# A change to a kernel

A Trainium2 kernel in Tile for eight cores. Each change is traced through the code before it is run; then its result is given, and at the end why.

## The inputs

From the reference program:

~~~python
kernel_name = 'mk_macaron_d1_jaxref_r8_adf06d'
~~~

The reference program's inputs, by name, type and shape, before any split over the cores:

~~~text
L0_attn_x: bfloat16 [4, 512, 256]
L0_attn_wq: bfloat16 [2048, 256]
L0_attn_wk: bfloat16 [512, 256]
L0_attn_wv: bfloat16 [512, 256]
L0_attn_wo: bfloat16 [256, 2048]
L0_attn_key_weights: bfloat16 [16]
L0_ffn_router_w: bfloat16 [256, 8]
L0_ffn_router_b: bfloat16 [8]
L0_ffn_expert_w: bfloat16 [8, 256, 256]
L0_ffn_expert_b: bfloat16 [8, 256]
L0_ffn_proj_w: bfloat16 [256, 256]
L0_ffn_proj_b: bfloat16 [256]
L0_ffn_norm_w: bfloat16 [256]
~~~

## The kernel

This version passes the check below.

~~~python
import numpy as np
import ml_dtypes
from concourse import mybir, bass
from concourse.libnrt import PhysicalAddress, get_dma_mask_from_physical, logical_to_physical_core_id
from concourse.kernels.custom_comms.operand import DstId, remote_transfer
ALL = ("core_a", "core_b", "hbm")
BF = mybir.dt.bfloat16
F32 = mybir.dt.float32
U32 = mybir.dt.uint32
ACT = mybir.ActivationFunctionType
ALU = mybir.AluOpType
PE, POOL, SP = mybir.EngineType.PE, mybir.EngineType.Pool, mybir.EngineType.SP
S, D, E, HD, NH = 512, 256, 8, 128, 16
SCALE = HD ** -0.5
def input_shard_spec():
    return {
        "L0_attn_x": (("core_a", "core_b"), None, None),
        "L0_attn_wq": (ALL, None),
        "L0_attn_wk": (("core_a", "core_b"), "hbm"),
        "L0_attn_wv": (("core_a", "core_b"), "hbm"),
        "L0_attn_wo": (None, ALL),
        "L0_attn_key_weights": (ALL,),
    }
def _tables():
    half = HD // 2
    inv = 1.0 / 10000.0 ** (np.arange(half, dtype=np.float32) / half)
    t = np.zeros((2, 128, 640), np.float32)
    for p in range(2):
        tok = np.concatenate([128 * j + 64 * p + np.arange(64) for j in range(4)]).astype(np.float32)
        ang = inv[:, None] * tok[None, :]
        c, s = np.cos(ang), np.sin(ang)
        t[p, :64, 0:256] = c
        t[p, 64:, 0:256] = c
        t[p, :64, 256:512] = s
        t[p, 64:, 256:512] = -s
        tri = (np.arange(64)[:, None] <= np.arange(64)[None, :]).astype(np.float32)
        oth = np.full((64, 64), float(p), np.float32)
        t[p, :64, 512:576], t[p, 64:, 512:576] = tri, oth
        t[p, :64, 576:640], t[p, 64:, 576:640] = oth, tri
    return t.astype(ml_dtypes.bfloat16)
def _consts():
    c = np.zeros((128, 136), np.float32)
    c[:, :128] = np.eye(128)
    c[:, 128:] = np.arange(8)[None, :]
    return c.astype(ml_dtypes.bfloat16)
def _phys(lg, node):
    return logical_to_physical_core_id(lg, node, trn_type="TRN2")
NARMS = 128 if [_phys(i, 0) for i in range(128)] == [_phys(i, 1) for i in range(128)] else 512
def kernel(tc, ins, outs):
    nc = tc.nc
    x, out = ins["L0_attn_x"], outs[0]
    V, A, G, T, SY = nc.vector, nc.scalar, nc.gpsimd, nc.tensor, nc.sync
    tabs = nc.inline_tensor(_tables(), name="ropemask")
    cons = nc.inline_tensor(_consts(), name="consts")
    import contextlib
    with contextlib.ExitStack() as st:
        cp = st.enter_context(tc.sbuf_pool(name="const", bufs=1))
        wp = st.enter_context(tc.sbuf_pool(name="work", bufs=2))
        pp = st.enter_context(tc.psum_pool(name="ps", bufs=1))
        def sb(shape, dt, name):
            return cp.tile(shape, dt, name=name)
        def ps(tag, bufs, dt=F32, n=512):
            return pp.tile([128, n], dt, name=tag, tag=tag, bufs=bufs)
        pid = SY.partition_id()
        par = SY.snap(pid & 1)
        wqn = sb([128, 2, 256], BF, "wqn")
        wkvn = sb([128, 256], BF, "wkvn")
        won = sb([128, 2, 256], BF, "won")
        kwb = sb([128, 2], BF, "kwb")
        con = sb([128, 136], BF, "con")
        xin = sb([128, 2, 256], BF, "xin")
        ew = sb([128, 2, 8, 256], BF, "ew")
        pw = sb([128, 2, 256], BF, "pw")
        rw = sb([128, 2, 8], BF, "rw")
        nw = sb([128, 256], BF, "nw")
        tab = sb([128, 640], BF, "tab")
        ident = con[:, 0:128]
        iota = con[:, 128:136]
        warm = sb([128, 512], BF, "warm")
        V.memset(warm[:], 0.0)
        brow = sb([128, 2312], BF, "brow")
        V.memset(brow[:, 0:2048], 0.0)
        V.memset(brow[:, 2048:2312], 0.0)
        ones = sb([128, 128], BF, "ones")
        V.memset(ones[:], 1.0)
        eb, pb, rb = brow[:, 0:2048], brow[:, 2048:2304], brow[:, 2304:2312]
        mhalf = sb([128, 1], F32, "mhalf")
        V.memset(mhalf[:], -0.5)
        xv = x[0].rearrange("(q j s i) d -> s q j i d", q=2, j=2, s=2)
        ewv = ins["L0_ffn_expert_w"].rearrange("e (h k) f -> k h e f", k=128)
        for q in range(2):
            SY.dma_start(out=xin[:, q, :], in_=xv[bass.ds(par, 1), q].rearrange("o j i d -> (o j) i d"))
        A.dma_start(out=con[:], in_=cons[:, :])
        for ih in range(2):
            G.dma_start(out=ew[:, ih, 0:4, :], in_=ewv[:, ih, 0:4, :])
            SY.dma_start(out=ew[:, ih, 4:8, :], in_=ewv[:, ih, 4:8, :])
        A.dma_start(out=rw[:], in_=ins["L0_ffn_router_w"].rearrange("(h k) e -> k h e", k=128))
        A.dma_start(out=eb[0:1, :], in_=ins["L0_ffn_expert_b"][:, :].rearrange("e f -> (e f)").unsqueeze(0))
        A.dma_start(out=rb[0:1, :], in_=ins["L0_ffn_router_b"][:].unsqueeze(0))
        A.dma_start(out=pb[0:1, :], in_=ins["L0_ffn_proj_b"][:].unsqueeze(0))
        A.dma_start(out=wqn[:], in_=ins["L0_attn_wq"].rearrange("(h p) i -> p h i", p=128))
        A.dma_start(out=kwb[:], in_=ins["L0_attn_key_weights"][:].partition_broadcast(128))
        SY.dma_start(out=pw[:], in_=ins["L0_ffn_proj_w"].rearrange("(h k) f -> k h f", k=128))
        A.dma_start(out=wkvn[:, 0:128], in_=ins["L0_attn_wk"][:, :])
        SY.dma_start(out=wkvn[:, 128:256], in_=ins["L0_attn_wv"][:, :])
        A.dma_start(out=won[:], in_=ins["L0_attn_wo"].rearrange("(h p) i -> p h i", p=128))
        SY.dma_start(out=nw[:], in_=ins["L0_ffn_norm_w"][:].partition_broadcast(128))
        SY.dma_start(out=tab[:], in_=tabs[bass.ds(par, 1), :, :].rearrange("o p f -> (o p) f"))
        nwh = sb([128, 256], BF, "nwh")
        epsc = sb([128, 2], F32, "epsc")
        V.memset(epsc[:, 0:1], 1e-5)
        V.memset(epsc[:, 1:2], 1e-6)
        pmh = sb([128, 2], F32, "pmh")
        V.memset(pmh[:, 0:1], 0.5)
        V.memset(pmh[:, 1:2], -0.5)
        prime = sb([128, 1], F32, "prime")
        A.activation(out=prime[:], in_=mhalf[:], func=ACT.Silu)
        idrep = sb([128, 128, 8], BF, "idrep")
        V.tensor_copy(idrep[:], ident.unsqueeze(2).to_broadcast([128, 128, 8]))
        wmine = sb([128, 1280], BF, "wmine")
        wall = sb([128, 8, 1280], BF, "wall")
        KK = sb([128, 2, 2, 2, 64, 4], BF, "KK")
        VV = sb([128, 2, 2, 4, 129], BF, "VV")
        fin = sb([128, 2, 2, 4, 256], BF, "fin")
        fs = sb([128, 2, 256], BF, "fs")
        V.memset(VV[:, :, :, :, 128:129], 1.0)
        class LN:
            def __init__(self, xa, dst, tag):
                self.xa, self.dst, self.tag = xa, dst, tag
            def stats(self):
                tag = self.tag
                stt = wp.tile([128, 6], F32, name="st" + tag, tag="st")
                V.bn_stats(stt[:], self.xa)
                self.mv = wp.tile([128, 2], F32, name="mv" + tag, tag="mv")
                V.bn_aggr(self.mv[:], stt[:])
                self.rs = wp.tile([128, 1], F32, name="rs" + tag, tag="rs")
                ve = wp.tile([128, 1], F32, name="ve" + tag, tag="ve")
                G.tensor_tensor(out=ve[:], in0=self.mv[:, 1:2], in1=epsc[:, 0:1], op=ALU.add)
                G.tensor_tensor(out=self.rs[:], in0=ve[:], in1=mhalf[:], op=ALU.pow)
            def norm(self):
                self.xn = wp.tile([128, 256], BF, name="xn" + self.tag, tag="xn")
                V.tensor_scalar(out=self.xn[:], in0=self.xa, scalar1=self.mv[:, 0:1], scalar2=self.rs[:],
                                op0=ALU.subtract, op1=ALU.mult)
            def tr(self):
                pt = ps("t", 1, BF, 1024)
                for ih in range(2):
                    T.transpose(pt[:, ih * 128:ih * 128 + 128], self.xn[:, ih * 128:ih * 128 + 128], ident)
                V.tensor_copy(self.dst, pt[:, 0:256].rearrange("p (h t) -> p h t", h=2))
        class FFN:
            def __init__(self, xa, xo, tag, bank):
                self.xa, self.xo, self.tag, self.bank = xa, xo, tag, bank
                self.xnT = self.t("xT", [2, 128], BF)
                self.ln = LN(xa, self.xnT[:], tag)
                self.ph = {}
            def t(self, n, shape, dt=F32):
                return wp.tile([128] + shape, dt, name=n + self.tag, tag=n)
            def rt(self):
                t = self.t
                self.py = ps(self.bank, 1)
                pl = self.py[:, 256:264]
                for ih in range(2):
                    T.matmul(pl, lhsT=self.xnT[:, ih, :], rhs=rw[:, ih, :], start=ih == 0, stop=False)
                T.matmul(pl, lhsT=ones[:], rhs=rb[:], start=False, stop=True)
                mx, mi, df, th, lg = t("mx", [8]), t("mi", [8], U32), t("df", [1]), t("th", [1]), t("lg", [8])
                V.tensor_copy(lg[:], pl)
                V.max(out=mx[:], in_=lg[:])
                V.tensor_tensor(out=df[:], in0=mx[:, 0:1], in1=mx[:, 1:2], op=ALU.subtract)
                V.max_index(out=mi[:], in_max=mx[:], in_values=lg[:])
                A.activation(out=th[:], in_=df[:], func=ACT.Tanh, scale=0.5)
                self.mf = t("mf", [2])
                V.tensor_copy(self.mf[:], mi[:, 0:2])
                self.th = th
            def rt2(self):
                t = self.t
                w2, wa, we = t("w2", [2]), t("wa", [2, 8]), t("we", [8], BF)
                V.tensor_scalar(out=w2[:], in0=pmh[:], scalar1=self.th[:], scalar2=0.5, op0=ALU.mult, op1=ALU.add)
                for k in range(2):
                    V.tensor_scalar(out=wa[:, k, :], in0=iota, scalar1=self.mf[:, k:k + 1], scalar2=w2[:, k:k + 1],
                                    op0=ALU.is_equal, op1=ALU.mult)
                V.tensor_tensor(out=we[:], in0=wa[:, 0, :], in1=wa[:, 1, :], op=ALU.add)
                self.Dg = t("D", [128, 8], BF)
                V.tensor_tensor(out=self.Dg[:], in0=idrep[:], in1=we[:].unsqueeze(1).to_broadcast([128, 128, 8]), op=ALU.mult)
            def pre(self, u):
                self.ph[u] = ps("b", 3)
                T.matmul(self.ph[u][:], lhsT=ones[:], rhs=eb[:, 512 * u:512 * u + 512], start=True, stop=False)
            def h(self, u):
                if u == 0:
                    self.S = self.t("S", [8, 256], BF)
                if u not in self.ph:
                    self.pre(u)
                ph = self.ph[u]
                for ih in range(2):
                    T.matmul(ph[:], lhsT=self.xnT[:, ih, :], rhs=ew[:, ih, 2 * u:2 * u + 2, :], start=False, stop=ih == 1)
                A.activation(out=self.S[:, 2 * u:2 * u + 2, :], in_=ph[:].rearrange("p (e f) -> p e f", e=2), func=ACT.Silu)
            def y0(self):
                py = self.py
                T.matmul(py[:, 0:256], lhsT=ones[:], rhs=pb[:], start=True, stop=False)
                for ih in range(2):
                    T.matmul(py[:, ih * 128:ih * 128 + 128], lhsT=self.xnT[:, ih, :], rhs=ident, start=False, stop=False)
            def comb(self):
                pc = ps("b", 3)
                for fh in range(2):
                    for e in range(8):
                        T.matmul(pc[:, fh * 128:fh * 128 + 128], lhsT=self.S[:, e, fh * 128:fh * 128 + 128], rhs=self.Dg[:, :, e],
                                 start=e == 0, stop=e == 7)
                self.cT = self.t("cT", [256], BF)
                A.copy(out=self.cT[:], in_=pc[:, 0:256])
            def proj(self):
                t, py = self.t, self.py
                for fh in range(2):
                    T.matmul(py[:, 0:256], lhsT=self.cT[:, fh * 128:fh * 128 + 128], rhs=pw[:, fh, :], start=False, stop=fh == 1)
                sq, ss, ms, self.rr = t("sq", [256]), t("ss", [1]), t("ms", [1]), t("rr", [1])
                A.activation(out=sq[:], in_=py[:, 0:256], func=ACT.Square, scale=1.0 / 16, accum_out=ss[:])
                G.tensor_tensor(out=ms[:], in0=ss[:], in1=epsc[:, 1:2], op=ALU.add)
                G.tensor_tensor(out=self.rr[:], in0=ms[:], in1=mhalf[:], op=ALU.pow)
            def fin(self):
                yn = self.t("yn", [256])
                V.scalar_tensor_tensor(out=yn[:], in0=self.py[:, 0:256], scalar=self.rr[:], in1=nwh[:], op0=ALU.mult, op1=ALU.mult)
                V.tensor_tensor(out=self.xo, in0=yn[:], in1=self.xa, op=ALU.add)
        x1 = sb([128, 2, 256], F32, "x1")
        x2 = sb([128, 2, 256], F32, "x2")
        xT2 = [sb([128, 2, 128], BF, "xT2%d" % q) for q in range(2)]
        Qs = [sb([128, 16, 128], BF, "Q%d" % q) for q in range(2)]
        PTs = [[sb([128, 2 + 2 * q, 4, 128], BF, "PT%d%d" % (q, i)) for i in range(4)] for q in range(2)]
        wqs = sb([128, 2, 256], BF, "wqs")
        for q in range(2):
            for t in PTs[q]:
                V.memset(t[:, 2 * q + 1, :, 0:64], 0.0)
        def prep1():
            for h in range(2):
                V.tensor_scalar(out=wqs[:, h, :], in0=wqn[:, h, :], scalar1=kwb[:, h:h + 1], scalar2=None, op0=ALU.mult)
            pt = ps("v", 2, BF, 1024)
            for ih in range(2):
                for h in range(2):
                    T.transpose(pt[:, ih * 256 + h * 128:ih * 256 + h * 128 + 128], wqs[:, h, ih * 128:ih * 128 + 128], ident)
                T.transpose(pt[:, 512 + ih * 128:640 + ih * 128], wkvn[:, ih * 128:ih * 128 + 128], ident)
            A.copy(out=wmine[:, 0:768], in_=pt[:, 0:768])
        def prep2():
            pt = ps("v", 2, BF, 1024)
            for hh in range(2):
                for oh in range(2):
                    T.transpose(pt[:, hh * 256 + oh * 128:hh * 256 + oh * 128 + 128], won[:, oh, hh * 128:hh * 128 + 128], ident)
            A.copy(out=wmine[:, 768:1280], in_=pt[:, 0:512])
        def rope(dst, src, q, tag, off):
            ta = wp.tile([128, 4, 128], BF, name="ra" + tag, tag="ra" + tag[3:])
            tb = wp.tile([128, 4, 128], BF, name="rb" + tag, tag="rb" + tag[3:])
            C = tab[:, q * 128:q * 128 + 128].unsqueeze(1).to_broadcast([128, 4, 128])
            for lo, hi in ((64, 0), (0, 64)):
                Sn = tab[hi:hi + 64, 256 + q * 128:384 + q * 128].unsqueeze(1).to_broadcast([64, 4, 128])
                off.tensor_tensor(out=tb[lo:lo + 64, :, :], in0=src[hi:hi + 64], in1=Sn, op=ALU.mult)
            off.tensor_tensor(out=ta[:], in0=src, in1=C, op=ALU.mult)
            for d, ix in dst:
                off.tensor_tensor(out=d, in0=ix(ta), in1=ix(tb), op=ALU.add)
        def par_ix(e):
            return lambda t: t[:].rearrange("p g (e i) -> p e g i", e=2)[:, e]
        krs, qrs = {}, {}
        def kproj(q):
            kr = wp.tile([128, 4, 128], BF, name="kr%d" % q, tag="kr")
            pk = ps("b", 3)
            for g in range(4):
                for ih in range(2):
                    T.matmul(pk[:, g * 128:g * 128 + 128], lhsT=wall[:, 2 * g + ih, 512:640], rhs=xT2[q][:, ih, :],
                             start=ih == 0, stop=ih == 1)
            A.copy(out=kr[:], in_=pk[:].rearrange("p (g t) -> p g t", g=4))
            krs[q] = kr
        def krope(q):
            rope([(KK[:, q, e, e].rearrange("p i g -> p g i"), par_ix(e)) for e in range(2)], krs[q][:], q, "k%d" % q, V)
        def vproj(q):
            pv = ps("b", 3)
            for ih in range(2):
                T.matmul(pv[:], lhsT=xT2[q][:, ih, :],
                         rhs=wall[:].rearrange("p (g h) c -> p h g c", h=2)[:, ih, :, 640:768], start=ih == 0, stop=ih == 1)
            for e in range(2):
                A.copy(out=VV[64 * e:64 * e + 64, q, e, :, 0:128],
                       in_=pv[64 * e:64 * e + 64, :].rearrange("p (g d) -> p g d", g=4))
        def exchange(q):
            for arm in tc.SwitchCoreId([POOL], n=NARMS):
                me, pp_ = arm.pa.phys, _phys(arm.logical ^ 1, arm.node_id_4 & 1)
                pa = PhysicalAddress.from_phys(pp_)
                full = get_dma_mask_from_physical(me, pp_)
                engs = [e for e in range(16) if full >> e & 1]
                parts = [sum(1 << e for e in engs[i::4]) for i in range(4)]
                tr = [(KK[:, q, 0, 0], KK[:, q, 0, 1]), (KK[:, q, 1, 1], KK[:, q, 1, 0]),
                      (VV[0:64, q, 0], VV[64:128, q, 0]), (VV[64:128, q, 1], VV[0:64, q, 1])]
                cc.remote_dma_fused([
                    remote_transfer(dst_ids=[DstId(rid=pa.rid, pnc=pa.pnc)], dma_engine_mask=m, remote_sem=s_kv[q].sem, src=a, dst=b)
                    for m, (a, b) in zip(parts, tr)])
        def exwait(q):
            cc.wait_inc(s_kv[q], 16, acquire=[KK[:, q], VV[:, q]])
        def qproj(q, g):
            qr = wp.tile([128, 4, 128], BF, name="qr", tag="qr", bufs=8)
            pq = ps("b", 3)
            for k in range(4):
                h = 4 * g + k
                for ih in range(2):
                    T.matmul(pq[:, k * 128:k * 128 + 128],
                             lhsT=wall[:, h // 2, ih * 256 + (h % 2) * 128:ih * 256 + (h % 2) * 128 + 128],
                             rhs=xT2[q][:, ih, :], start=ih == 0, stop=ih == 1)
            A.copy(out=qr[:], in_=pq[:].rearrange("p (g t) -> p g t", g=4))
            qrs[q, g] = qr
        def qrope(q, g, E=V):
            rope([(Qs[q][:, 4 * g:4 * g + 4, :], lambda t: t[:])], qrs[q, g][:], q, "q%d%d" % (q, g) + ("p" if E is G else ""), E)
        class Attn:
            def __init__(self, q):
                self.q, self.nj, self.On, self.OT = q, 2 + 2 * q, {}, {}
            def S(self, g, js=None):
                q, nj = self.q, self.nj
                PT = PTs[q][g]
                for j in js or list(range(2 * q, nj)) + list(range(2 * q)):
                    c0 = 64 if j == nj - 1 else 0
                    w = 128 - c0
                    pS = ps("b", 3)
                    T.matmul(pS[:, 0:4 * w], lhsT=KK[:, j // 2, j % 2, :, :, g].rearrange("p s i -> p (s i)"),
                             rhs=Qs[q][:, 4 * g:4 * g + 4, c0:128], start=True, stop=True)
                    A.activation(out=PT[:, j, :, c0:128], in_=pS[:, 0:4 * w].rearrange("p (h t) -> p h t", h=4),
                                 func=ACT.Exp, scale=SCALE)
                    if j >= 2 * q:
                        m = tab[:, 512 + 64 * (j % 2):576 + 64 * (j % 2)].unsqueeze(1).to_broadcast([128, 4, 64])
                        (G if q else V).tensor_tensor(out=PT[:, j, :, c0:c0 + 64], in0=PT[:, j, :, c0:c0 + 64], in1=m, op=ALU.mult)
            def P(self, g, hs=(0, 1)):
                PT, nj = PTs[self.q][g], self.nj
                if 0 in hs:
                    self.On[g] = wp.tile([128, 4, 128], BF, name="On", tag="On")
                On = self.On[g]
                for h2 in hs:
                    pv = ps("v", 2)
                    for k in range(2):
                        h = 2 * h2 + k
                        for j in range(nj):
                            T.matmul(pv[:, k * 129:k * 129 + 129], lhsT=PT[:, j, h, :],
                                     rhs=VV[:, j // 2, j % 2, g, :], start=j == 0, stop=j == nj - 1)
                    pvv = pv[:, 0:258].rearrange("p (h d) -> p h d", h=2)
                    rc = wp.tile([128, 2], F32, name="rc", tag="rc")
                    V.reciprocal(rc[:], pvv[:, :, 128])
                    V.tensor_tensor(out=On[:, 2 * h2:2 * h2 + 2, :], in0=pvv[:, :, 0:128],
                                    in1=rc[:].unsqueeze(2).to_broadcast([128, 2, 128]), op=ALU.mult)
            def T(self, g):
                pt = ps("t", 1, BF, 1024)
                for h in range(4):
                    T.transpose(pt[:, h * 128:h * 128 + 128], self.On[g][:, h, :], ident)
                OT = self.OT[g] = wp.tile([128, 4, 128], BF, name="OT", tag="OT")
                A.copy(out=OT[:], in_=pt[:, 0:512].rearrange("p (h t) -> p h t", h=4))
            def W(self, g):
                if g == 0:
                    self.po = ps("o", 1)
                for h in range(4):
                    hg = 4 * g + h
                    T.matmul(self.po[:, 0:256], lhsT=self.OT[g][:, h, :],
                             rhs=wall[:, hg // 2, 768 + (hg % 2) * 256:1024 + (hg % 2) * 256],
                             start=hg == 0, stop=hg == 15)
                if g == 3:
                    V.tensor_tensor(out=x2[:, self.q, :], in0=self.po[:, 0:256], in1=x1[:, self.q, :], op=ALU.add)
        def send(q):
            for arm in tc.SwitchCoreId([POOL], n=NARMS):
                rank = arm.logical % 8
                node = arm.node_id_4 & 1
                me, p0 = arm.pa.phys, _phys(arm.logical - rank, node)
                pa = PhysicalAddress.from_phys(p0)
                full = get_dma_mask_from_physical(me, p0)
                engs = [e for e in range(16) if full >> e & 1]
                r64 = 64 * (rank & 1)
                cc.remote_dma_fused([remote_transfer(
                    dst_ids=[DstId(rid=pa.rid, pnc=pa.pnc)], dma_engine_mask=sum(1 << e for e in engs[s::2]),
                    remote_sem=(s_f0, s_f1)[q].sem, src=fs[64 * s:64 * s + 64, q, :],
                    dst=fin[r64:r64 + 64, q, s, rank // 2, :]) for s in range(2)])
        st.enter_context(tc.manual_schedule(engines={PE, POOL, mybir.EngineType.Activation, mybir.EngineType.DVE}))
        a = [FFN(xin[:, q, :], x1[:, q, :], "a%d" % q, "yo"[q]) for q in range(2)]
        k = [LN(x1[:, q, :], xT2[q][:], "k%d" % q) for q in range(2)]
        t0, t1 = Attn(0), Attn(1)
        def warmup(n):
            pw_ = ps("v", 2)
            for _ in range(n):
                T.matmul(pw_[:], lhsT=warm[:, 0:128], rhs=warm[:], start=True, stop=True)
        warmup(14)
        a[0].ln.stats(); a[1].ln.stats()
        a[0].ln.norm(); a[0].ln.tr(); a[1].ln.norm(); a[0].pre(0); a[0].pre(1); a[0].rt()
        a[0].h(0); a[0].h(1); a[1].ln.tr(); a[0].rt2(); a[0].h(2); a[0].h(3); prep1(); a[1].rt(); a[0].y0(); prep2()
        cc = st.enter_context(tc.collective(replica_groups=[list(range(8))],
                                            shared_outs=[wall[:], KK[:], VV[:], fin[:]], sems=5))
        s_w, s_k0, s_k1, s_f0, s_f1 = cc.sems
        s_kv = (s_k0, s_k1)
        inc = cc.remote_dma_broadcast_einops(wall[:], wmine[:], remote_sem=s_w, repeat="R p f -> S p R f")
        V.tensor_scalar(out=nwh[:], in0=nw[:], scalar1=0.5, scalar2=None, op0=ALU.mult)
        a[0].comb(); a[1].rt2(); a[1].h(0); a[0].proj(); a[1].h(1); a[0].fin(); k[0].stats(); a[1].h(2); a[1].h(3)
        a[1].y0(); k[0].norm(); a[1].comb(); k[0].tr(); a[1].proj()
        cc.wait_inc(s_w, inc, acquire=[wall[:]])
        kproj(0); vproj(0); a[1].fin(); k[1].stats(); krope(0); qproj(0, 0)
        exchange(0)
        qproj(0, 1); k[1].norm(); k[1].tr(); qrope(0, 0); qproj(0, 2); qproj(0, 3); qrope(0, 1); kproj(1); vproj(1)
        exwait(0)
        t0.S(0); krope(1)
        exchange(1)
        qproj(1, 2); qproj(1, 3); t0.S(1); qrope(0, 2); qrope(1, 2, G); qrope(1, 3, G); t0.P(0); qproj(1, 0); t0.S(2); qrope(0, 3)
        t0.T(0); t0.P(1); qproj(1, 1); t0.S(3); qrope(1, 0); t0.W(0); t0.T(1); t0.P(2); qrope(1, 1)
        exwait(1)
        t1.S(0, [2, 3]); t0.W(1); t0.T(2); t0.P(3); t1.S(0, [0, 1]); t0.W(2); t1.S(1, [2, 3]); t0.T(3); t1.S(1, [0])
        t1.P(0, [0]); t0.W(3); t1.S(1, [1]); t1.P(0, [1])
        c = [FFN(x2[:, q, :], fs[:, q, :], "c%d" % q, "y") for q in range(2)]
        c[0].ln.stats(); t1.S(2, [2]); t1.T(0); t1.P(1, [0]); t1.S(2, [3]); c[0].ln.norm(); c[0].ln.tr(); t1.P(1, [1])
        t1.S(2, [0]); c[0].rt(); t1.W(0); t1.S(2, [1])
        t1.S(3, [2]); t1.T(1); t1.P(2, [0]); t1.S(3, [3]); c[0].rt2(); t1.P(2, [1]); t1.S(3, [0]); t1.W(1); t1.S(3, [1])
        c[0].h(0); t1.T(2); c[0].h(1); t1.P(3, [0]); c[0].h(2); t1.P(3, [1]); c[0].h(3); t1.W(2); t1.T(3); c[0].y0(); c[0].comb()
        c[1].pre(0); c[0].proj(); c[1].pre(1); t1.W(3)
        c[1].ln.stats(); c[0].fin()
        send(0)
        c[1].pre(2); warmup(6); c[1].ln.norm(); c[1].ln.tr(); c[1].rt()
        c[1].h(0); c[1].rt2(); c[1].h(1); c[1].h(2); c[1].h(3); c[1].y0(); c[1].comb(); c[1].proj(); c[1].fin()
        send(1)
        ov = out.rearrange("b (j p) d -> j p b d", p=128)
        for arm in tc.SwitchCoreId([POOL, SP, mybir.EngineType.Activation], n=NARMS):
            if arm.logical % 8:
                continue
            node = arm.node_id_4 & 1
            tot = sum(bin(get_dma_mask_from_physical(_phys(arm.logical + r, node), arm.pa.phys)).count("1") for r in range(8))
            for q in range(2):
                cc.wait_inc((s_f0, s_f1)[q], tot, acquire=[fin[:, q]])
                for s in range(2):
                    (SY, A)[s].dma_start(out=ov[2 * q + s], in_=fin[:, q, s])
~~~

## The check

Each version is built for the chip and then run in the instruction-level simulator with its race detector on. The run must end, and the outputs must be finite and agree with the reference within bounds. A version can fail by a data race, a semaphore race, a deadlock, NaN or inf, wrong values, a read of memory that it has not written, or a refusal by the build. The simulator fills memory that was never written with NaN and refuses most reads of bytes that still belong to an earlier tile. Tile gives a tile its slot at its first write; tiles of one tag take their slots in the order in which the code first writes them, while other ready work may be reordered; a deadlock over slots is found when the kernel is built.

## Change 1, to the kernel above

~~~diff
--- before.py
+++ after.py
@@ -12,6 +12,7 @@
 PE, POOL, SP = mybir.EngineType.PE, mybir.EngineType.Pool, mybir.EngineType.SP
 S, D, E, HD, NH = 512, 256, 8, 128, 16
 SCALE = HD ** -0.5
+LO, HI, NGOOD = 1e-25, 1e25, 128
 def input_shard_spec():
     return {
         "L0_attn_x": (("core_a", "core_b"), None, None),
@@ -38,6 +39,15 @@
         t[p, :64, 512:576], t[p, 64:, 512:576] = tri, oth
         t[p, :64, 576:640], t[p, 64:, 576:640] = oth, tri
     return t.astype(ml_dtypes.bfloat16)
+def _addmask():
+    m = np.zeros((2, 128, 4, 128), np.float32)
+    for p in range(2):
+        tok = np.concatenate([64 * p + np.arange(64), 128 + 64 * p + np.arange(64)])
+        for e in range(2):
+            owner = (p, 1 - p) if e == 0 else (1 - p, p)
+            key = np.concatenate([128 * e + 64 * o + np.arange(64) for o in owner])
+            m[p, :, 2 + e, :] = np.where(key[None, :] > tok[:, None], -3e38, 0.0)
+    return m.reshape(2, 128, 512).astype(ml_dtypes.bfloat16)
 def _consts():
     c = np.zeros((128, 136), np.float32)
     c[:, :128] = np.eye(128)
@@ -51,6 +61,7 @@
     x, out = ins["L0_attn_x"], outs[0]
     V, A, G, T, SY = nc.vector, nc.scalar, nc.gpsimd, nc.tensor, nc.sync
     tabs = nc.inline_tensor(_tables(), name="ropemask")
+    amks = nc.inline_tensor(_addmask(), name="addmask")
     cons = nc.inline_tensor(_consts(), name="consts")
     import contextlib
     with contextlib.ExitStack() as st:
@@ -74,6 +85,7 @@
         rw = sb([128, 2, 8], BF, "rw")
         nw = sb([128, 256], BF, "nw")
         tab = sb([128, 640], BF, "tab")
+        amk = sb([128, 512], BF, "amk")
         ident = con[:, 0:128]
         iota = con[:, 128:136]
         warm = sb([128, 512], BF, "warm")
@@ -106,6 +118,7 @@
         A.dma_start(out=won[:], in_=ins["L0_attn_wo"].rearrange("(h p) i -> p h i", p=128))
         SY.dma_start(out=nw[:], in_=ins["L0_ffn_norm_w"][:].partition_broadcast(128))
         SY.dma_start(out=tab[:], in_=tabs[bass.ds(par, 1), :, :].rearrange("o p f -> (o p) f"))
+        SY.dma_start(out=amk[:], in_=amks[bass.ds(par, 1), :, :].rearrange("o p f -> (o p) f"))
         nwh = sb([128, 256], BF, "nwh")
         epsc = sb([128, 2], F32, "epsc")
         V.memset(epsc[:, 0:1], 1e-5)
@@ -223,6 +236,8 @@
         Qs = [sb([128, 16, 128], BF, "Q%d" % q) for q in range(2)]
         PTs = [[sb([128, 2 + 2 * q, 4, 128], BF, "PT%d%d" % (q, i)) for i in range(4)] for q in range(2)]
         wqs = sb([128, 2, 256], BF, "wqs")
+        rcs = [sb([128, 16], F32, "rcs%d" % q) for q in range(2)]
+        cnt = sb([1, 2], mybir.dt.int32, "cnt")
         for q in range(2):
             for t in PTs[q]:
                 V.memset(t[:, 2 * q + 1, :, 0:64], 0.0)
@@ -330,10 +345,10 @@
                             T.matmul(pv[:, k * 129:k * 129 + 129], lhsT=PT[:, j, h, :],
                                      rhs=VV[:, j // 2, j % 2, g, :], start=j == 0, stop=j == nj - 1)
                     pvv = pv[:, 0:258].rearrange("p (h d) -> p h d", h=2)
-                    rc = wp.tile([128, 2], F32, name="rc", tag="rc")
-                    V.reciprocal(rc[:], pvv[:, :, 128])
+                    rc = rcs[self.q][:, 4 * g + 2 * h2:4 * g + 2 * h2 + 2]
+                    V.reciprocal(rc, pvv[:, :, 128])
                     V.tensor_tensor(out=On[:, 2 * h2:2 * h2 + 2, :], in0=pvv[:, :, 0:128],
-                                    in1=rc[:].unsqueeze(2).to_broadcast([128, 2, 128]), op=ALU.mult)
+                                    in1=rc.unsqueeze(2).to_broadcast([128, 2, 128]), op=ALU.mult)
             def T(self, g):
                 pt = ps("t", 1, BF, 1024)
                 for h in range(4):
@@ -350,6 +365,49 @@
                              start=hg == 0, stop=hg == 15)
                 if g == 3:
                     V.tensor_tensor(out=x2[:, self.q, :], in0=self.po[:, 0:256], in1=x1[:, self.q, :], op=ALU.add)
+        def check(q):
+            f1 = wp.tile([128, 16], F32, name="f1", tag="f1")
+            V.tensor_scalar(out=f1[:], in0=rcs[q][:], scalar1=LO, scalar2=None, op0=ALU.is_ge)
+            f2 = wp.tile([128, 16], F32, name="f2", tag="f2")
+            V.scalar_tensor_tensor(out=f2[:], in0=rcs[q][:], scalar=HI, in1=f1[:], op0=ALU.is_le, op1=ALU.mult)
+            f3 = wp.tile([128, 1], BF, name="f3", tag="f3")
+            V.tensor_reduce(out=f3[:], in_=f2[:], axis=mybir.AxisListType.X, op=ALU.min)
+            pn = ps("t", 1)
+            T.matmul(pn[0:1, 0:1], lhsT=f3[:], rhs=ones[:, 0:1], start=True, stop=True)
+            V.tensor_copy(cnt[0:1, q:q + 1], pn[0:1, 0:1])
+        def guard(q):
+            nk = 256 + 256 * q
+            good = nc.values_load(cnt[0:1, q:q + 1], engines=(PE, mybir.EngineType.Activation, mybir.EngineType.DVE),
+                                  min_val=0, max_val=128)
+            with tc.If(good < NGOOD):
+                V.tensor_copy(x2[:, q, :], x1[:, q, :])
+                for h in range(16):
+                    g = h // 4
+                    def t(n, shape, dt=F32):
+                        return wp.tile([128] + shape, dt, name="g%s%d_%d" % (n, q, h), tag="g" + n, bufs=1)
+                    pS = ps("b", 3)
+                    T.matmul(pS[:, 0:nk], lhsT=Qs[q][:, h, :],
+                             rhs=KK[:, 0:q + 1, :, :, :, g].rearrange("p j e s i -> p (j e) (s i)"), start=True, stop=True)
+                    sc, mx, nm, sm, ri = t("sc", [512]), t("mx", [1]), t("nm", [1]), t("sm", [1]), t("ri", [1])
+                    V.scalar_tensor_tensor(out=sc[:, 0:nk], in0=pS[:, 0:nk], scalar=SCALE, in1=amk[:, 512 - nk:512], op0=ALU.mult, op1=ALU.add)
+                    V.tensor_reduce(out=mx[:], in_=sc[:, 0:nk], axis=mybir.AxisListType.X, op=ALU.max)
+                    V.tensor_scalar(out=nm[:], in0=mx[:], scalar1=-1.0, scalar2=None, op0=ALU.mult)
+                    pr, pT, oT = t("pr", [512], BF), t("pT", [512], BF), t("oT", [128], BF)
+                    A.activation(out=pr[:, 0:nk], in_=sc[:, 0:nk], func=ACT.Exp, bias=nm[:], accum_out=sm[:])
+                    V.reciprocal(ri[:], sm[:])
+                    V.tensor_scalar(out=pr[:, 0:nk], in0=pr[:, 0:nk], scalar1=ri[:], scalar2=None, op0=ALU.mult)
+                    pt = ps("t", 1, BF, 1024)
+                    for j in range(nk // 128):
+                        T.transpose(pt[:, 128 * j:128 * j + 128], pr[:, 128 * j:128 * j + 128], ident)
+                    A.copy(out=pT[:, 0:nk], in_=pt[:, 0:nk])
+                    pv = ps("v", 2)
+                    for j in range(nk // 128):
+                        T.matmul(pv[:, 0:128], lhsT=VV[:, j // 2, j % 2, g, 0:128], rhs=pT[:, 128 * j:128 * j + 128],
+                                 start=j == 0, stop=j == nk // 128 - 1)
+                    A.copy(out=oT[:], in_=pv[:, 0:128])
+                    pw_ = ps("v", 2)
+                    T.matmul(pw_[:, 0:256], lhsT=oT[:], rhs=wall[:, h // 2, 768 + (h % 2) * 256:1024 + (h % 2) * 256], start=True, stop=True)
+                    V.tensor_tensor(out=x2[:, q, :], in0=pw_[:, 0:256], in1=x2[:, q, :], op=ALU.add)
         def send(q):
             for arm in tc.SwitchCoreId([POOL], n=NARMS):
                 rank = arm.logical % 8
@@ -395,12 +453,14 @@
         exwait(1)
         t1.S(0, [2, 3]); t0.W(1); t0.T(2); t0.P(3); t1.S(0, [0, 1]); t0.W(2); t1.S(1, [2, 3]); t0.T(3); t1.S(1, [0])
         t1.P(0, [0]); t0.W(3); t1.S(1, [1]); t1.P(0, [1])
+        check(0); guard(0)
         c = [FFN(x2[:, q, :], fs[:, q, :], "c%d" % q, "y") for q in range(2)]
         c[0].ln.stats(); t1.S(2, [2]); t1.T(0); t1.P(1, [0]); t1.S(2, [3]); c[0].ln.norm(); c[0].ln.tr(); t1.P(1, [1])
         t1.S(2, [0]); c[0].rt(); t1.W(0); t1.S(2, [1])
         t1.S(3, [2]); t1.T(1); t1.P(2, [0]); t1.S(3, [3]); c[0].rt2(); t1.P(2, [1]); t1.S(3, [0]); t1.W(1); t1.S(3, [1])
         c[0].h(0); t1.T(2); c[0].h(1); t1.P(3, [0]); c[0].h(2); t1.P(3, [1]); c[0].h(3); t1.W(2); t1.T(3); c[0].y0(); c[0].comb()
-        c[1].pre(0); c[0].proj(); c[1].pre(1); t1.W(3)
+        c[1].pre(0); c[0].proj(); c[1].pre(1); check(1); t1.W(3)
+        guard(1)
         c[1].ln.stats(); c[0].fin()
         send(0)
         c[1].pre(2); warmup(6); c[1].ln.norm(); c[1].ln.tr(); c[1].rt()
~~~

### Trace

**1. The diff by hunk.**
- Constants `LO, HI, NGOOD`, and the host function `_addmask()` giving [2, 128, 512] bf16.
- `amks` inline tensor, `amk` tile [128, 512], one SP DMA.
- `rcs` (two [128, 16] fp32 tiles) and `cnt` [1, 2] int32; `rc` in `Attn.P` becomes a slice of `rcs`.
- `check(q)`: work tags f1, f2, f3, one PSUM tile of tag "t", a write of `cnt`.
- `guard(q)`: `values_load`, `tc.If`, work tags g* with `bufs=1`, PSUM tags "b", "t", "v", writes of `x2`.
- Calls: `check(0); guard(0)` after `t1.P(0, [1])`; `check(1)` before `t1.W(3)`; `guard(1)` after it.

**2. `amk`: who writes it, and its indices.** `SY.dma_start(out=amk[:], in_=amks[bass.ds(par, 1), ...])` fills all 128 × 512 elements, the same form as `tab`. The read is `amk[:, 512 - nk:512]`: q=0 has nk=256, columns 256..511, the blocks set by `m[p, :, 2 + e, :]`; q=1 has nk=512, with columns 0..255 zero. -3e38 fits the bf16 exponent range, and a scaled score added to it stays finite. The bytes exist before any read.

**3. Does `rcs` hold every value that `check` reads?** `rcs[self.q][:, 4 * g + 2 * h2:4 * g + 2 * h2 + 2]`: g=0, h2=0 writes 0..1; g=1, h2=1 writes 6..7; g=3, h2=1 writes 14..15. Sixteen columns, eight calls per q. For q=0, `t0.P(0)` to `t0.P(3)` all stand before `check(0)`. For q=1 the last is `t1.P(3, [1])`, before `check(1)`. The reciprocal writes a [128, 2] slice from `pvv[:, :, 128]`, also [128, 2], and the multiply broadcasts `rc.unsqueeze(2)`. No column is left as NaN fill.

**4. `check` operands.** f1 is 0 or 1 by `is_ge` 1e-25; f2 is (rcs ≤ 1e25) · f1; both inputs lie in SBUF from partition 0, so start quadrants agree. f3 is a `min` of sixteen flags into bf16. Could the builder call that low-precision accumulation? A minimum sums nothing, and 0 and 1 are exact; the printed lines do not show the builder's test, so a small doubt stays. The matmul has lhsT [128, 1], rhs [128, 1], output `pn[0:1, 0:1]`: one fp32 in one bank. It carries `start=True`; the Trainium skill's PSUM page says such a matmul clears the written-bits and overwrites. `V.tensor_copy(cnt[0:1, q:q + 1], pn[0:1, 0:1])` converts 128.0 to int32 128, exact. DVE may read PSUM.

**5. PSUM banks.** Tags: t 1, v 2, b 3, yo as y 1 and o 1: eight banks, no new tag. At `check(0)`, the last "t" user is `t1`'s predecessor `t0.T(3)`, emptied by `A.copy(out=OT...)`; the next is `c[0].ln.tr()` later in code. At `check(1)`, the last is `t1.T(3)`, the next `c[1].ln.tr()`. Neither waits for anything behind itself.

**6. Slots inside `guard`.** For q=0 no "b" tile is open: `t1.S(1, [1])` is drained by its Exp. For q=1, `c[1].pre(0)` and `c[1].pre(1)` stand earlier and stay open until `c[1].h(0)` and `c[1].h(1)`, behind the guard. Two of three "b" slots are held. Does `pS` deadlock? Head h=0 takes the third slot, read by the `sc` instruction; h=1 needs it back, and that release comes from a DVE instruction of the same block; h=15 likewise. Slots come from a free pool, so one free slot carries all sixteen. It would close into a cycle only under strict rotation. After the block, `c[1].pre(2)` takes that slot, and `h(3)` takes one freed by `h(0)`. For "v", `pv` and `pw_` alternate, read by `A.copy` and the DVE add; the earlier `t1.P` tiles are read by their multiply. For "t", `pt` is emptied each trip. The g* tags with one slot reuse after readers of the preceding head; `oT`'s reader is the output matmul. The open `self.py` lives in "y", which the guard never touches.

**7. Is the branch taken?** `good < NGOOD` is 128 < 128 when all rows are healthy. Each query sees at least its own key, so every sum is positive. The former version passed with unshifted exponentials, so sums were finite; a reciprocal outside 1e-25..1e25 would need logits beyond about 57 in size. Input magnitudes are not printed, so both paths deserve a check.

**8. The taken path.** Scores: `Qs[q][:, h, :]` [128, 128] against `KK[:, 0:q + 1, :, :, :, g]`. KK strides are 1024, 512, 256, 4, 1 elements: (j e) merges at 512, (s i) at 4; the moving side is 2·(q+1) × 128, thus 256 or 512 columns, one bank. Key order: `krope` writes `KK[:, q, e, e]` and the peer fills `[0, 1]` and `[1, 0]`, so e=0 is (own, peer), e=1 is (peer, own), matching `owner`. `bias=nm[:]`, `accum_out=sm[:]` are [128, 1] fp32. `pT` is keys by tokens; `VV` as stationary gives head-dim by tokens; `oT` against the wo slice gives tokens by 256. VV's partition halves follow the same order. Each DVE operation has at most one PSUM tensor. The values are correct, and `x2` starts from `x1`.

**9. Control flow.** The block's instructions lie only on PE, ACT and DVE, exactly the `engines=` of `values_load`; GpSimd and SP have none. `cnt` is written by DVE before the load in code, and Tile orders that tile access. A skipped block must still satisfy later waits; Tile makes all semaphores and schedules the block as a unit. The internals are not printed. `guard(0)` lies before `c[0].ln.stats()`, and `guard(1)` before `c[1].ln.stats()`, so `c[0]` and `c[1]` each read their half of `x2` after its writers.

**10. Other accesses.** `wall`, `KK`, `VV` were acquired by `wait_inc` earlier, and no remote write to them starts later: both exchanges precede. `c[0].fin()` after `guard(1)` reads `x2[:, 0]`, untouched by q=1. Space growth is about 7 KiB on a total far under the limit.

**11. Weighing.** No fault follows from the printed lines. The riskiest new access is `pS = ps("b", 3)` in `guard(1)` with two slots held; it closes on the `sc` read that frees the third. Remaining doubt: a builder objection to the bf16 `min`, or to the conditional under manual scheduling. The expectation is that the build succeeds, the branch is skipped, and outputs agree.

Verdict before the run: it passes the check (chance of passing: 69 in 100).

### Result

The version deadlocked.

~~~text
concourse.bass_interp.DeadlockException: Deadlock detected!
Tile b_2564 (needed by I-2562, BassTileConditionalBlock from kernel.py::382) is waiting for a slot of tag 'b' (without tag= or offset=, a tile's tag is its name) of pool 'ps' (bufs=3); only 2 of that tag's slots are held (by b_2523, b_2534), but this control-flow block can't start until as many are free as its body uses.
If the tiles on a line above must be live at the same time, raise bufs= for their tag or give some of them another tag.
Core 0, ins I-3061, InstBNStats from kernel.py::146 deadlocked waiting for instruction I-3059, InstTensorTensor from kernel.py::410 to complete in instruction I-3061
Core 0, ins I-3061, InstBNStats from kernel.py::146 deadlocked waiting for instruction I-2562, BassTileConditionalBlock from kernel.py::382 to start in instruction I-3061
Core 0, ins I-3063, InstBNStatsAggregate from kernel.py::148 deadlocked waiting for instruction I-3061, InstBNStats from kernel.py::146 to complete in instruction I-3063
Core 0, ins I-3066, InstTensorTensor from kernel.py::151 deadlocked waiting for instruction I-3063, InstBNStatsAggregate from kernel.py::148 to complete in instruction I-3066
Core 0, ins I-3067, InstTensorTensor from kernel.py::152 deadlocked waiting for instruction I-3066, InstTensorTensor from kernel.py::151 to complete in instruction I-3067
Core 0, ins I-3069, InstTensorScalarPtr from kernel.py::231 deadlocked waiting for instruction I-3063, InstBNStatsAggregate from kernel.py::148 to start in instruction I-3069
Core 0, ins I-3070, InstTensorTensor from kernel.py::232 deadlocked waiting for instruction I-3069, InstTensorScalarPtr from kernel.py::231 to complete in instruction I-3070
Core 0, ins I-3071, BassTileSwitchBlock from kernel.py::412 deadlocked waiting for instruction I-3070, InstTensorTensor from kernel.py::232 to complete in instruction I-3071
[cut]
~~~

## Trying a fix

The message says that I-2562, a conditional block, waits for tag 'b' of pool 'ps' (bufs=3) while b_2523 and b_2534 hold two slots. Those are likely c[1].pre(0) and c[1].pre(1), which stand before guard(1); their tiles are released only after c[1].h(0) and c[1].h(1), behind the block. The body writes sixteen `pS` tiles, and a block starts only with as many slots free as its body uses, so one free slot does not serve; step 6 assumed that it would. I-3061 waits for I-2562; the printed list is cut. The line at fault is `pS = ps("b", 3)` in guard. A repair needs a bank free at both guards: "o" is emptied by each W(3) addition before its guard, leaving the early pre calls alone. Tags "v" and "t" hold nothing open there.

~~~diff
--- before.py
+++ after.py
@@ -386,5 +386,5 @@
                     def t(n, shape, dt=F32):
                         return wp.tile([128] + shape, dt, name="g%s%d_%d" % (n, q, h), tag="g" + n, bufs=1)
-                    pS = ps("b", 3)
+                    pS = ps("o", 1)
                     T.matmul(pS[:, 0:nk], lhsT=Qs[q][:, h, :],
                              rhs=KK[:, 0:q + 1, :, :, :, g].rearrange("p j e s i -> p (j e) (s i)"), start=True, stop=True)
~~~

The blocks no longer ask for "b", so the two open tiles cannot hold them back. Tag "o" has one slot: t0.W(3) ends its use before guard(0), t1.W(0) opens it after, and t1.W(3) ends it before guard(1). Each head's `sc` read releases it for the next. PSUM stays at eight banks. The main risk is a second fault behind the deadlock, in the conditional, the count load or the race check, since the simulation had not completed. Chance of passing: 79 in 100.

The patched version passed the check.

The pass confirms that the wait on tag "b" held the block, and that the build and the check accept both guards with `ps("o", 1)`; the patched version was not run on a chip. That the early `pre` calls hold the slots is read from the code: they write the only "b" tiles begun before `guard(1)` whose last use stands behind it. The patch cures the fault. In the taken branch the scores of all heads now share one slot. Moving `c[1].pre(0)` and `c[1].pre(1)` behind `guard(1)` would be another repair; it was not run.

## Why change 1 failed

The deciding rule comes from the message: a control-flow block "can't start until as many are free as its body uses". No count is printed; the body evidently claims more than the 3 - 2 = 1 free "b" slot, likely all three. Before the change no block stood between `c[1].pre(0)` and `c[1].h(0)` that drew on "b", so the early tiles held up only later tiles that could wait for one slot.

On a chip. The build stops while the instructions are being ordered, so no program exists and nothing reaches a chip.

The trace in hindsight. Step 6 went wrong. It found both held tiles and the dependence behind the guard, then closed on "Slots come from a free pool, so one free slot carries all sixteen" and on the `sc` read. It took slots trip by trip, like straight-line code.

A `tc.If` is scheduled as a discrete unit, as step 9 itself said, so its slots must be free when it starts. Three printed pieces showed the danger: `ps("b", 3)` inside a 16-trip loop, two `pre` calls ahead of `guard(1)`, and `stats` behind it. The rule on free slots is stated only by the message. Step 11 repeated the wrong closure.

Step 5 is also false in a detail: after `check(0)`, the next "t" users are `guard(0)`'s own `pt` and then `t1.T(0)`, not `c[0].ln.tr()`; likewise `guard(1)`'s `pt` comes before `c[1].ln.tr()`. Neither slip changes the result. Step 10's "about 7 KiB" is too high: the added tiles come to just under 6 KiB a partition, which changes nothing either. Step 7's question of a taken branch does not matter to the deadlock, since the block is ordered while building. Its bound of about 57 holds for a single key; a sum over 512 keys passes 1e25 from logits of about 51. The pass of the patched version does not show that the branch was taken.

To carry over. When a conditional block is added to a Tile kernel, list the tiles of each tag held open across it and compare the free slots with what the whole body claims, not with one trip of its loop. If a held tile is released only by work that depends on the block or must be ordered after it, the shortage is a deadlock.
